# A change to a kernel

A Trainium2 kernel in raw Bass. Each change is traced through the code before it is run; then its result is given, and at the end why.

## The inputs

The reference program's inputs, by name, type and shape:

~~~text
x: float32 [16, 512, 512]
ctx_768: float32 [16, 120, 384]
g_xattn: float32 [1]
g_ffn: float32 [1]
L0_xattn_Wq: float32 [512, 512]
L0_xattn_bq: float32 [512]
L0_xattn_Wk: float32 [384, 512]
L0_xattn_bk: float32 [512]
L0_xattn_Wv: float32 [384, 512]
L0_xattn_bv: float32 [512]
L0_xattn_Wo: float32 [512, 512]
L0_xattn_bo: float32 [512]
L0_ffn_weight_q: int8 [512, 512]
L0_ffn_weight_scale: float32 [512]
L0_ffn_bias: float32 [512]
~~~

## The kernel

This version passes the check below. Parts that the changes do not touch are left out, as marked.

~~~python
from contextlib import ExitStack
import numpy as np
import concourse.bass as bass
from concourse import mybir
ALU = mybir.AluOpType
ACT = mybir.ActivationFunctionType
AX = mybir.AxisListType
F32 = mybir.dt.float32
F32R = mybir.dt.float32r
BF16 = mybir.dt.bfloat16
I8 = mybir.dt.int8
I32 = mybir.dt.int32
P = 128
HEADS = 16
DH = 32
ROWG = P // DH
BANK = 512
QRING = 5
LN_EPS = 1e-5
Q_EPS = 1e-6
Q_MAX = 127.0
MAGIC = 1.5 * 2.0 ** 23
def nth(n, per, k=0):
    return n * per + k + 1
def gated_layer(nc, x, x_t, ctx_t, consts_f32, consts_bf16, consts_pick, g_xattn, g_ffn, wq, bq, wk, bk, wv, bv, wo, bo,
                wq8, w_scale, w_bias, out):
    B, S, D = x.shape
    PAIRS, _, CT, KEYS2 = ctx_t.shape
    KEYS = KEYS2 // 2
    QT = S // P
    DT = D // P
    SCALE = float(DH) ** -0.5
    assert S == BANK and D == BANK and QT == 4 and DT == 4 and HEADS == DT * ROWG and B == 2 * PAIRS and B >= 4
    x_v = x.rearrange("b (t p) d -> b t p d", t=QT)
    out_v = out.rearrange("b (t p) d -> b t p d", t=QT)
    rstd_rows = nc.dram_tensor("rstd_rows", (2, S), F32).ap()
    rstd_v = rstd_rows.rearrange("h (t p) -> h p t", t=QT)
    with ExitStack() as ctx:
        def sb(name, shape, dt=F32):
            return ctx.enter_context(nc.sbuf_tensor(name, shape, dt))
        def ps(name, shape, dt=F32):
            return ctx.enter_context(nc.psum_tensor(name, shape, dt))
        def sem(name):
            return ctx.enter_context(nc.semaphore(name))
# ... lines 45 to 59 left out
        ln_stats, ln_mv = sb("ln_stats", [P, QT, 6]), sb("ln_mv", [P, QT, 2])
# ... lines 61 to 87 left out
        bank_a, bank_b = ps("bank_a", [P, BANK]), ps("bank_b", [P, BANK])
# ... lines 89 to 96 left out
        rstd_stored, rstd_landed = sem("rstd_stored"), sem("rstd_landed")
# ... lines 98 to 106 left out
        rows_ready = sem("rows_ready")
        x_stats, x_mean, x_pool = sem("x_stats"), sem("x_mean"), sem("x_pool")
        x_scaled, xt_hi_done, x_split = sem("x_scaled"), sem("xt_hi_done"), sem("x_split")
        ctx_hi_done, ctx_split = sem("ctx_hi_done"), sem("ctx_split")
        k_done, k_hi_done, k_split = sem("k_done"), sem("k_hi_done"), sem("k_split")
        q_done, q_hi_done, q_split = sem("q_done"), sem("q_hi_done"), sem("q_split")
        v_done, v_ready = sem("v_done"), sem("v_ready")
        a_done, max_done, max_split = sem("a_done"), sem("max_done"), sem("max_split")
        max_turned, max_copied = sem("max_turned"), sem("max_copied")
# ... lines 116 to 118 left out
        xb_ready = sem("xb_ready")
        proj_done, x1_ready = sem("proj_done"), sem("x1_ready")
        x1_stats, x1_mean, x1_pool = sem("x1_stats"), sem("x1_mean"), sem("x1_pool")
        cen_ready, amax_done, q_steps = sem("cen_ready"), sem("amax_done"), sem("q_steps")
# ... lines 123 to 132 left out
        REST = 5
        PAIR = 2 * DT
        STRIPS = [slice(r * DH, (r + 1) * DH) for r in range(ROWG)]
        def is_batch(n):
            return 0 <= n < B
        def keys_of(n):
            return slice((n % 2) * KEYS, (n % 2 + 1) * KEYS)
        def key_tiles(n):
            return n // 2, 2 * (n % 2), 2 * (n % 2) + 1
        def ring(n, j):
            return (n * DT + j) % QRING
        def x1_of(n):
            return x1 if n < B - 1 else xt
        def flat(tile):
            return tile[:].rearrange("p c n -> p (c n)")
        @block.sync
        def _(sp):
            def load(landed, dst, src):
                sp.dma_start(dst, src).then_inc(landed, 16)
            def rows(w):
                return w.rearrange("(c p) n -> p c n", p=P)
            def load_x(n, t):
                if n > 1 or t >= 2:
                    sp.wait_ge(x_stats, nth(n, QT, t) - 2)
                load(x_landed[t % 2], x_in[:, t % 2], x_v[n, t])
            def load_xt(n):
                if n > 0:
                    sp.wait_ge(x_split, nth(n - 1, DT, 3))
                load(xt_landed, xt[:], x_t[n])
            def store_rstd(n):
                sp.wait_ge(x_pool, nth(n, 2, 1))
                sp.dma_start(rstd_v[n % 2], ln_rstd[:], allow_slow_non_contiguous=True).then_inc(rstd_stored, 16)
            def load_rstd(n):
                sp.wait_ge(rstd_stored, 16 * (n + 1))
                if n > 0:
                    sp.wait_ge(x_scaled, nth(n - 1, DT, 3))
                load(rstd_landed, rstd_b[:], rstd_rows[n % 2].partition_broadcast(P))
            def load_residual(n, t):
                if n == B - 1:
                    sp.wait_ge(x_split, nth(n, DT, 3))
                elif n > 0:
                    sp.wait_ge(out_stored[t], 16 * n)
                else:
                    sp.wait_ge(wk_lo_done, CT)
                    sp.wait_ge(wq_mean, 1)
                load(r_landed[t] if n < B - 1 else last_landed[t], x1_of(n)[:, t], x_v[n, t])
            def load_ctx(pair):
                if pair > 0:
                    sp.wait_ge(ctx_split, pair)
                load(ctx_landed, ctx_sb[:], ctx_t[pair])
            def store(n, t):
                sp.wait_ge(out_ready, nth(n, QT, t))
                sp.dma_start(out_v[n, t], x1_of(n)[:, t]).then_inc(out_stored[t], 16)
            for t in range(QT):
                load(x0_landed[t], x0_stage[:, t], x_v[0, t])
            load(wq_landed, wq_stage[:], rows(wq))
            load_xt(0)
            load(bq_landed, bq_c[:], bq)
            load(bv_landed, bv_r[:], bv.partition_broadcast(P))
            load_x(1, 0)
            load_x(1, 1)
            store_rstd(0)
            load_rstd(0)
            load(ident_landed, ident_f[:], consts_f32)
            sp.wait_ge(x_stats, nth(0, QT, 3))
            load(wo_landed, wo_stage[:], rows(wo))
            load_x(1, 2)
            load_x(1, 3)
            sp.wait_ge(wq_lo_done, DT)
            load(wv_landed, wv_stage, rows(wv))
            store_rstd(1)
            load_xt(1)
            load_rstd(1)
            load(rest_landed, u_sb[:].bitcast(I32), rows(wq8))
            load(rest_landed, gbo_r[:], bo.partition_broadcast(P))
            load(rest_landed, gws_r[:], w_scale.partition_broadcast(P))
            load(rest_landed, gbias_r[:], w_bias.partition_broadcast(P))
            load(rest_landed, ident_b[:], consts_bf16)
            load_ctx(1)
            load_x(2, 0)
            load_x(2, 1)
            load_x(2, 2)
            load_x(2, 3)
            def step(i):
                e, m, n, f = i - 2, i - 1, i + 2, i + 3
                if is_batch(n):
                    load_xt(n)
                    store_rstd(n)
                if is_batch(e):
                    store(e, 1)
                if is_batch(n):
                    load_rstd(n)
                if is_batch(f):
                    load_x(f, 0)
                    load_x(f, 1)
                if is_batch(m):
                    load_residual(m, 1)
                if is_batch(e):
                    store(e, 2)
                if is_batch(m):
                    load_residual(m, 2)
                if is_batch(f):
                    load_x(f, 2)
                if is_batch(e):
                    store(e, 3)
                if is_batch(n) and n % 2 == 0 and n // 2 + 1 < PAIRS:
                    load_ctx(n // 2 + 1)
                if is_batch(f):
                    load_x(f, 3)
                if is_batch(m):
                    load_residual(m, 3)
                    store(m, 0)
                if i < B - 1:
                    load_residual(i, 0)
            for i in range(0, B):
                if i == B - 1:
                    for t in range(QT):
                        load_residual(i, t)
                step(i)
            for t in range(1, QT):
                store(B - 2, t)
            for t in range(QT):
                store(B - 1, t)
            for t in range(QT):
                sp.wait_ge(out_stored[t], 16 * B)
        @block.tensor
        def _(pe):
            PASSES = 3
            def three(out_ap, stat, mov, first=True, last=True):
                for p, (a, b) in enumerate(((0, 0), (0, 1), (1, 0))):
                    ins = pe.matmul(out_ap, stat[a], mov[b], start=first and p == 0, stop=last and p == PASSES - 1)
                return ins
            def project_q(n, j, bank):
                cols = slice(j * P, (j + 1) * P)
                for c in range(DT):
                    if j == 0:
                        pe.wait_ge(x_split, nth(n, DT, c))
                        if n == 0:
                            pe.wait_ge(wq_lo_done, c + 1)
                    ins = three(bank[:], (wq_hi[:, c, cols], wq_lo[:, c, cols]), (xt_hi[:, c], xt_lo[:, c]),
                                c == 0, c == DT - 1)
                ins.then_inc(q_done, 1)
            def project_k(pair, j, bank):
                pe.wait_ge(ctx_split, pair + 1)
                cols = slice(j * P, (j + 1) * P)
                for c in range(CT):
                    ins = three(bank[:, 0:KEYS2], (wk_hi[:, c, cols], wk_lo[:, c, cols]), (ctx_hi[:, c], ctx_lo[:, c]),
                                c == 0, c == CT - 1)
                ins.then_inc(k_done, 1)
            def project_v(n, bank):
                pe.wait_ge(ctx_split, n // 2 + 1)
                for c in range(CT):
                    ins = three(bank[0:KEYS, :], (ctx_hi[:, c, keys_of(n)], ctx_lo[:, c, keys_of(n)]),
                                (wv_hi[:, c], wv_lo[:, c]), c == 0, c == CT - 1)
                ins.then_inc(v_done, 1)
            def scores_by_query(n, j):
                pe.wait_ge(q_split, nth(n, DT, j))
                pe.wait_ge(k_split, nth(n // 2, DT, j))
                q = (q_hi, q_lo)
                k = (k_hi[n // 2 % 2], k_lo[n // 2 % 2])
                for t in range(QT):
                    for p, (a, b) in enumerate(((0, 0), (1, 0), (0, 1))):
                        for r in range(ROWG):
                            ins = pe.matmul(scores[:, r, t * KEYS:(t + 1) * KEYS],
                                            q[a][STRIPS[r], ring(n, j), t * P:(t + 1) * P],
                                            k[b][STRIPS[r], j, keys_of(n)], start=p == 0, stop=p == PASSES - 1)
                ins.then_inc(a_done, 1)
            def turn_max(n, bank):
                pe.wait_ge(max_split, nth(n, 2, 1))
                for t in range(QT):
                    ins = pe.transpose(bank[:, t * P:(t + 1) * P],
                                       neg_max[:, t * ROWG:(t + 1) * ROWG].rearrange("p r c -> p (r c)").bitcast(F32),
                                       ident_f[:])
                ins.then_inc(max_turned, 1)
            def scores_by_key(i, j):
                q = (q_hi, q_lo)
                k = (k_hi[i // 2 % 2], k_lo[i // 2 % 2])
                for p, (a, b) in enumerate(((0, 0), (0, 1), (1, 0))):
                    for r in range(ROWG):
                        pe.matmul(scores[0:KEYS, r], k[a][STRIPS[r], j, keys_of(i)], q[b][STRIPS[r], ring(i, j)],
                                  start=p == 0, stop=False)
                for r in range(ROWG):
                    rows = slice(r * DH, r * DH + PAIR)
                    ins = pe.matmul(scores[0:KEYS, r], pick[rows, j:j + 1].broadcast_to([PAIR, KEYS]), neg_max_t[rows],
                                    start=False, stop=True)
                ins.then_inc(s_done, 1)
            def attend(i, j):
                pe.wait_ge(p_ready, nth(i, DT, j))
                if i > 0 or j > 0:
                    pe.wait_ge(o_norm, nth(i, DT, j) - 1)
                for r in range(ROWG):
                    h = slice((j * ROWG + r) * DH, (j * ROWG + r + 1) * DH)
                    pe.matmul(pv_ps[STRIPS[r], :], v_sb[i % 3][0:KEYS, h], probs[0:KEYS, r], start=True, stop=True)
                for r in range(ROWG):
                    ins = pe.matmul(sum_ps[STRIPS[r], :], ones_f[0:KEYS, :], probs[0:KEYS, r], start=True, stop=True)
                ins.then_inc(pv_done, 1)
            def project_o(m, t, bank):
                toks = slice(t * P, (t + 1) * P)
                for c in range(DT):
                    ins = three(bank[:], (o_hi[:, c, toks], o_lo[:, c, toks]), (wo_hi[:, c], wo_lo[:, c]),
                                c == 0, c == DT - 1)
                ins.then_inc(proj_done, 1)
            def turn_z(m, h, bank):
                turned = bank[:].bitcast(BF16)
                for t in (2 * h, 2 * h + 1):
                    pe.wait_ge(z_ready, nth(m, QT, t))
                    for c in range(DT):
                        at = (t % 2) * D + c * P
                        ins = pe.transpose(turned[:, at:at + P], z_b[t % 2][:, c * P:(c + 1) * P], ident_b[:])
                ins.then_inc(z_turned, 1)
            def quantised_layer(m, t, bank):
                pe.wait_ge(zt_ready, nth(m, 2, t // 2))
                for c in range(DT):
                    ins = pe.matmul(bank[:], zt[:, t % 2, c], w8_b[:, c], start=c == 0, stop=c == DT - 1)
                ins.then_inc(ffn_done, 1)
            def step(i):
                e, m, b, n = i - 2, i - 1, i + 1, i + 2
                pair, k0, k1 = key_tiles(n)
                pe.wait_ge(max_copied, nth(i, 1))
                scores_by_key(i, 0)
                if is_batch(m):
                    pe.wait_ge(o_split, nth(m, DT, 3))
                    if is_batch(b):
                        pe.wait_ge(q_split, nth(b, DT, 0))
                    else:
                        pe.wait_ge(x1_ready, nth(e, QT, 3))
                    project_o(m, 0, bank_a)
                pe.wait_ge(v_ready, nth(i, 1))
                if is_batch(e):
                    pe.wait_ge(u_ready, nth(e, QT, 1))
                attend(i, 0)
                if is_batch(e):
                    turn_z(e, 1, bank_b)
                if is_batch(b):
                    scores_by_query(b, 0)
                    if is_batch(e):
                        pe.wait_ge(zt_ready, nth(e, 2, 1))
                    project_q(b, 1, bank_b)
                if is_batch(e):
                    pe.wait_ge(x1_ready, nth(m, QT, 0))
                    quantised_layer(e, 2, bank_a)
                if is_batch(b):
                    pe.wait_ge(max_done, nth(b, DT, 0))
                scores_by_key(i, 1)
                if is_batch(e):
                    if is_batch(b):
                        pe.wait_ge(q_split, nth(b, DT, 1))
                    quantised_layer(e, 3, bank_b)
                if is_batch(m):
                    if is_batch(e):
                        pe.wait_ge(u_ready, nth(e, QT, 2))
                    else:
                        pe.wait_ge(x1_ready, nth(m, QT, 0))
                    project_o(m, 1, bank_a)
                attend(i, 1)
                if is_batch(n):
                    if is_batch(e):
                        pe.wait_ge(u_ready, nth(e, QT, 3))
                    else:
                        pe.wait_ge(q_split, nth(b, DT, 1))
                    project_k(pair, k0, bank_b)
                if is_batch(b):
                    scores_by_query(b, 1)
                if is_batch(n):
                    if is_batch(m):
                        pe.wait_ge(x1_ready, nth(m, QT, 1))
                    else:
                        pe.wait_ge(q_split, nth(b, DT, 0))
                    project_k(pair, k1, bank_a)
                if is_batch(b):
                    if is_batch(n):
                        pe.wait_ge(k_split, nth(pair, DT, k0))
                    else:
                        pe.wait_ge(u_ready, nth(e, QT, 3))
                    project_q(b, 2, bank_b)
                if is_batch(b):
                    pe.wait_ge(max_done, nth(b, DT, 1))
                else:
                    pe.wait_ge(p_ready, nth(i, DT, 1))
                scores_by_key(i, 2)
                if is_batch(m):
                    if is_batch(n):
                        pe.wait_ge(k_split, nth(pair, DT, k1))
                    else:
                        pe.wait_ge(x1_ready, nth(m, QT, 1))
                    project_o(m, 2, bank_a)
                attend(i, 2)
                if is_batch(m):
                    if is_batch(b):
                        pe.wait_ge(q_split, nth(b, DT, 2))
                    else:
                        pe.wait_ge(u_ready, nth(e, QT, 3))
                    turn_z(m, 0, bank_b)
                if is_batch(b):
                    scores_by_query(b, 2)
                    if is_batch(m):
                        pe.wait_ge(zt_ready, nth(m, 2, 0))
                    else:
                        pe.wait_ge(q_split, nth(b, DT, 2))
                    project_q(b, 3, bank_b)
                if is_batch(m):
                    pe.wait_ge(x1_ready, nth(m, QT, 2))
                    quantised_layer(m, 0, bank_a)
                if is_batch(b):
                    pe.wait_ge(max_done, nth(b, DT, 2))
                else:
                    pe.wait_ge(p_ready, nth(i, DT, 2))
                scores_by_key(i, 3)
                if is_batch(m):
                    pe.wait_ge(u_ready, nth(m, QT, 0))
                    project_o(m, 3, bank_a)
                attend(i, 3)
                if is_batch(b):
                    scores_by_query(b, 3)
                if is_batch(n):
                    pe.wait_ge(q_split, nth(b, DT, 3))
                    project_v(n, bank_b)
                    if is_batch(m):
                        pe.wait_ge(x1_ready, nth(m, QT, 3))
                    else:
                        pe.wait_ge(k_split, nth(pair, DT, k1))
                    project_q(n, 0, bank_a)
                if is_batch(b):
                    if is_batch(n):
                        pe.wait_ge(v_ready, nth(n, 1))
                    else:
                        pe.wait_ge(q_split, nth(b, DT, 3))
                    turn_max(b, bank_b)
                if is_batch(m):
                    pe.wait_ge(o_norm, nth(i, DT, 3))
                    quantised_layer(m, 1, pv_ps)
            pe.wait_ge(consts_ready, 4)
            pe.wait_ge(wq_landed, 16)
            for c in range(DT):
                ins = pe.matmul(pv_ps[:], mean_of, wq_stage[:, c], start=c == 0, stop=c == DT - 1)
            ins.then_inc(wq_mean, 1)
            pe.wait_ge(wk_lo_done, CT)
            for j in range(DT):
                project_k(0, j, scores[:, j])
            project_q(0, 0, bank_a)
            project_q(0, 1, bank_b)
            scores_by_query(0, 0)
            project_q(0, 2, sum_ps)
            pe.wait_ge(max_done, nth(0, DT, 0))
            scores_by_query(0, 1)
            pe.wait_ge(wq_centred, DT)
            project_q(0, 3, pv_ps)
            pe.wait_ge(max_done, nth(0, DT, 1))
            scores_by_query(0, 2)
            pe.wait_ge(wv_lo_done, CT)
            project_v(0, bank_a)
            pe.wait_ge(q_split, nth(0, DT, 1))
            project_v(1, bank_b)
            pe.wait_ge(max_done, nth(0, DT, 2))
            scores_by_query(0, 3)
            pe.wait_ge(v_ready, nth(0, 1))
            project_q(1, 0, bank_a)
            pe.wait_ge(v_ready, nth(1, 1))
            pe.wait_ge(ident_landed, 16)
            turn_max(0, bank_b)
            pe.wait_ge(pick_ready, 1)
            step(0)
# ... lines 495 to 505 left out
            project_o(m, 2, scores[:, 2])
            pe.wait_ge(x1_ready, nth(e, QT, 3))
            quantised_layer(e, 2, bank_a)
            project_o(m, 3, scores[:, 3])
# ... lines 510 to 521 left out
        def _(act):
            def load(landed, dst, src):
                act.dma_start(dst, src).then_inc(landed, 16)
            def high_x(n, c):
                act.wait_ge(x_scaled, nth(n, DT, c))
                if n > 0:
                    act.wait_ge(q_done, nth(n - 1, DT, 3))
                act.activation(xt_hi[:, c], xt[:, c], ACT.Copy).then_inc(xt_hi_done, 1)
            def high_ctx(pair):
                act.wait_ge(ctx_landed, 16 * (pair + 1))
                if pair > 0:
                    act.wait_ge(v_done, nth(2 * pair - 1, 1))
                act.activation(flat(ctx_hi), flat(ctx_sb), ACT.Copy).then_inc(ctx_hi_done, 1)
            def high_k(pair, j, bank):
                act.wait_ge(k_done, nth(pair, DT, j))
                act.activation(k_hi[pair % 2][:, j], bank[:, 0:KEYS2], ACT.Identity,
                               bias=bk_c[:, j:j + 1]).then_inc(k_hi_done, 1)
            def high_q(n, j, bank):
                act.wait_ge(q_done, nth(n, DT, j))
                act.activation(q_hi[:, ring(n, j)], bank[:], ACT.Identity, bias=bq_c[:, j:j + 1]).then_inc(q_hi_done, 1)
            def copy_max(n, bank):
                act.wait_ge(max_turned, nth(n, 1))
                act.activation(neg_max_t[:], bank[:], ACT.Copy).then_inc(max_copied, 1)
            def exponentials(i, j):
                act.wait_ge(s_done, nth(i, DT, j))
                if i > 0 or j > 0:
                    act.wait_ge(pv_done, nth(i, DT, j) - 1)
                act.activation(probs[0:KEYS], scores[0:KEYS], ACT.Exp, scale=SCALE).then_inc(p_ready, 1)
            def log_sums(i, j):
                act.wait_ge(pv_done, nth(i, DT, j))
                if i > 0 or j > 0:
                    act.wait_ge(o_norm, nth(i, DT, j) - 1)
                act.activation(inv_sum[:], sum_ps[:], ACT.Ln).then_inc(log_done, 1)
            def invert_sums(i, j):
                act.wait_ge(log_done, nth(i, DT, j))
                act.activation(inv_sum[:], inv_sum[:], ACT.Exp, scale=-1.0).then_inc(inv_ready, 1)
            def high_o(i, j):
                act.wait_ge(o_norm, nth(i, DT, j))
                if i > 0:
                    act.wait_ge(proj_done, nth(i - 1, QT, 3))
                act.activation(o_hi[:, j], on[:, j], ACT.Copy).then_inc(o_hi_done, 1)
            def centre(m, t):
                act.wait_ge(x1_mean, nth(m, QT, t))
                if m > 0 or t >= 2:
                    act.wait_ge(z_ready, nth(m, QT, t) - 2)
                act.activation(cen[t % 2][:], x1_of(m)[:, t], ACT.Identity, scale=-1.0,
                               bias=x1_mv[:, t, 0:1]).then_inc(cen_ready, 1)
            def integers(m, t):
                act.wait_ge(scaled, nth(m, QT, t))
                if m > 0 or t >= 2:
                    act.wait_ge(z_turned, nth(m, 2, t // 2) - 1)
                act.activation(z_b[t % 2][:], cen[t % 2][:], ACT.Copy, bias=-MAGIC).then_inc(z_ready, 1)
            def copy_zt(m, h, bank):
                act.wait_ge(z_turned, nth(m, 2, h))
                if m > 0 or h > 0:
                    act.wait_ge(ffn_done, nth(m, QT, 2 * h) - 1)
                act.activation(zt[:].rearrange("p t c s -> p (t c s)"), bank[:].bitcast(BF16), ACT.Copy).then_inc(zt_ready, 1)
            def step(i):
                e, m, b, n = i - 2, i - 1, i + 1, i + 2
                pair, k0, k1 = key_tiles(n)
                exponentials(i, 0)
                if is_batch(n) and n % 2 == 0:
                    high_ctx(n // 2)
                if is_batch(m):
                    centre(m, 0)
                log_sums(i, 0)
                if is_batch(e):
                    copy_zt(e, 1, bank_b)
                invert_sums(i, 0)
                if is_batch(b):
                    high_q(b, 1, bank_b)
                exponentials(i, 1)
                if is_batch(m):
                    centre(m, 1)
                log_sums(i, 1)
                invert_sums(i, 1)
                if is_batch(n):
                    high_k(pair, k0, bank_b)
                    high_k(pair, k1, bank_a)
                if is_batch(m):
                    integers(m, 0)
                    integers(m, 1)
                if is_batch(b):
                    high_q(b, 2, bank_b)
                exponentials(i, 2)
                if is_batch(m):
                    centre(m, 2)
                log_sums(i, 2)
                if is_batch(m):
                    copy_zt(m, 0, bank_b)
                invert_sums(i, 2)
                if is_batch(b):
                    high_q(b, 3, bank_b)
                if is_batch(n):
                    for c in range(DT):
                        high_x(n, c)
                exponentials(i, 3)
                high_o(i, 0)
                high_o(i, 1)
                if is_batch(m):
                    centre(m, 3)
                log_sums(i, 3)
                invert_sums(i, 3)
                high_o(i, 2)
                high_o(i, 3)
                if is_batch(m):
                    integers(m, 2)
                    integers(m, 3)
                if is_batch(n):
                    high_q(n, 0, bank_a)
                if is_batch(b):
                    copy_max(b, bank_b)
            load(gates_landed, gates[:, 0:1], g_xattn.partition_broadcast(P))
            load(gates_landed, gates[:, 1:2], g_ffn.partition_broadcast(P))
            load(wk_landed, wk_stage, wk.rearrange("(c p) n -> p c n", p=P))
            load(ctx_landed, ctx_sb[:], ctx_t[0])
            load(bk_landed, bk_c[:], bk)
            load(picks_landed, picks[:], consts_pick)
            act.wait_ge(gates_landed, 32)
            act.activation(gates[:], gates[:], ACT.Tanh).then_inc(gates_ready, 1)
            act.preload_act_table_set("natural_log_exp_and_others")
            act.wait_ge(wk_landed, 16)
            for c in range(CT):
                act.activation(wk_hi[:, c], wk_stage[:, c], ACT.Copy).then_inc(wk_hi_done, 1)
            high_ctx(0)
            for c in range(DT):
                act.wait_ge(wq_centred, c + 1)
                act.activation(wq_hi[:, c], wq_stage[:, c], ACT.Copy).then_inc(wq_hi_done, 1)
            act.wait_ge(bk_landed, 16)
            for j in range(DT):
                high_k(0, j, scores[:, j])
            act.wait_ge(picks_landed, 16)
            act.activation(pick[:], picks[:], ACT.Copy).then_inc(pick_ready, 1)
            for c in range(DT):
                high_x(0, c)
            act.wait_ge(bq_landed, 16)
            high_q(0, 0, bank_a)
            high_q(0, 1, bank_b)
            high_q(0, 2, sum_ps)
            act.wait_ge(wv_landed, 16)
            for c in range(CT):
                act.activation(wv_hi[:, c], wv_stage[:, c], ACT.Copy).then_inc(wv_hi_done, 1)
            high_q(0, 3, pv_ps)
            for c in range(DT):
                high_x(1, c)
            act.wait_ge(wo_gated, 1)
            act.activation(flat(wo_hi), flat(wo_stage), ACT.Copy).then_inc(wo_hi_done, 1)
            high_q(1, 0, bank_a)
            copy_max(0, bank_b)
            act.wait_ge(wv_lo_done, CT)
            for i in range(0, B):
                if i == 1:
                    act.wait_ge(wo_lo_done, 1)
                step(i)
            e, m = B - 2, B - 1
            centre(m, 0)
            copy_zt(e, 1, bank_b)
            centre(m, 1)
            integers(m, 0)
            integers(m, 1)
            centre(m, 2)
            copy_zt(m, 0, bank_b)
            centre(m, 3)
            integers(m, 2)
            integers(m, 3)
            copy_zt(m, 1, scores[:, 0])
        @block.vector
        def _(dve):
            def x_statistics(n, t):
                if n == 0:
                    dve.wait_ge(x0_landed[t], 16)
                    tile = x0_stage[:, t]
                else:
                    dve.wait_ge(x_landed[t % 2], 16 * (2 * (n - 1) + t // 2 + 1))
                    tile = x_in[:, t % 2]
                dve.bn_stats(ln_stats[:, t], tile).then_inc(x_stats, 1)
                dve.wait_ge(x_stats, nth(n, QT, t))
                dve.bn_aggr(ln_mv[:, t], ln_stats[:, t]).then_inc(x_mean, 1)
            def low_x(n, c):
                dve.wait_ge(xt_hi_done, nth(n, DT, c))
                dve.tensor_tensor(xt_lo[:, c], xt[:, c], xt_hi[:, c].bitcast(F32), ALU.subtract).then_inc(x_split, 1)
            def low_ctx(pair):
                dve.wait_ge(ctx_hi_done, pair + 1)
                dve.tensor_tensor(flat(ctx_lo), flat(ctx_sb), flat(ctx_hi).bitcast(F32), ALU.subtract).then_inc(ctx_split, 1)
            def low_k(pair, j, bank):
                dve.wait_ge(k_hi_done, nth(pair, DT, j))
                dve.scalar_tensor_tensor(out=k_lo[pair % 2][:, j], in0=bank[:, 0:KEYS2], scalar=bk_c[:, j:j + 1],
                                         in1=k_hi[pair % 2][:, j].bitcast(F32), op0=ALU.add,
                                         op1=ALU.subtract).then_inc(k_split, 1)
            def low_q(n, j, bank):
                dve.wait_ge(q_hi_done, nth(n, DT, j))
                dve.scalar_tensor_tensor(out=q_lo[:, ring(n, j)], in0=bank[:], scalar=bq_c[:, j:j + 1],
                                         in1=q_hi[:, ring(n, j)].bitcast(F32), op0=ALU.add,
                                         op1=ALU.subtract).then_inc(q_split, 1)
            def bias_v(n, bank):
                dve.wait_ge(v_done, nth(n, 1))
                dve.tensor_tensor(v_sb[n % 3][0:KEYS], bank[0:KEYS], bv_r[0:KEYS], ALU.add).then_inc(v_ready, 1)
            def maxima(n, j):
                if j == 0 and n > 0:
                    dve.wait_ge(max_split, nth(n - 1, 2, 1))
                dve.wait_ge(a_done, nth(n, DT, j))
                dve.tensor_reduce(row_max[:].rearrange("p (t r) j -> p r t j", r=ROWG)[:, :, :, j],
                                  scores[:, :, 0:QT * KEYS].rearrange("p r (t k) -> p r t k", t=QT),
                                  AX.X, ALU.max).then_inc(max_done, 1)
            def split_max(n):
                dve.wait_ge(max_done, nth(n, DT, 3))
                dve.tensor_scalar(neg_max[:, :, 0:DT], row_max[:], -1.0, None, ALU.mult).then_inc(max_split, 1)
                dve.wait_ge(max_split, nth(n, 2, 0))
                dve.scalar_tensor_tensor(out=neg_max[:, :, DT:PAIR], in0=row_max[:], scalar=-1.0,
                                         in1=neg_max[:, :, 0:DT].bitcast(F32), op0=ALU.mult,
                                         op1=ALU.subtract).then_inc(max_split, 1)
            def normalise_o(i, j):
                dve.wait_ge(inv_ready, nth(i, DT, j))
                if i > 0:
                    dve.wait_ge(o_split, nth(i - 1, DT, j))
                dve.tensor_tensor(on[:, j], pv_ps[:], inv_sum[:], ALU.mult).then_inc(o_norm, 1)
            def residual(m, t, bank):
                dve.wait_ge(proj_done, nth(m, QT, t))
                dve.wait_ge(xb_ready, nth(m, QT, t))
                dve.tensor_tensor(x1_of(m)[:, t], bank[:], x1_of(m)[:, t], ALU.add).then_inc(x1_ready, 1)
            def x1_statistics(m, t):
                dve.wait_ge(x1_ready, nth(m, QT, t))
                dve.bn_stats(x1_stat[:, t], x1_of(m)[:, t]).then_inc(x1_stats, 1)
                dve.wait_ge(x1_stats, nth(m, QT, t))
                dve.bn_aggr(x1_mv[:, t], x1_stat[:, t]).then_inc(x1_mean, 1)
            def quant_max(m, t):
                dve.wait_ge(cen_ready, nth(m, QT, t))
                dve.tensor_reduce(q_amax[:, t:t + 1], cen[t % 2][:], AX.X, ALU.max,
                                  apply_absolute_value=True).then_inc(amax_done, 1)
            def quant_factors(m, h):
                two = slice(2 * h, 2 * h + 2)
                dve.wait_ge(amax_done, nth(m, QT, 2 * h + 1))
                dve.wait_ge(x1_pool, nth(m, 4, 2 * h + 1))
                dve.tensor_tensor(q_top[:, two], q_amax[:, two], x1_rstd[:, two], ALU.mult).then_inc(q_steps, 1)
                dve.wait_ge(q_steps, nth(m, 8, 4 * h))
                dve.tensor_scalar(q_xs[:, two], q_top[:, two], Q_EPS, 1.0 / Q_MAX, ALU.max,
                                  ALU.mult).then_inc(q_steps, 1)
                dve.wait_ge(q_steps, nth(m, 8, 4 * h + 1))
                dve.reciprocal(q_rec[:, two], q_xs[:, two]).then_inc(q_steps, 1)
                dve.wait_ge(q_steps, nth(m, 8, 4 * h + 2))
                dve.scalar_tensor_tensor(out=q_mul[:, two], in0=q_rec[:, two], scalar=-1.0, in1=x1_rstd[:, two],
                                         op0=ALU.mult, op1=ALU.mult).then_inc(q_steps, 1)
            def quant_round(m, t):
                dve.wait_ge(q_steps, nth(m, 8, 4 * (t // 2) + 3))
                dve.tensor_scalar(cen[t % 2][:], cen[t % 2][:], q_mul[:, t:t + 1], MAGIC, ALU.mult,
                                  ALU.add).then_inc(scaled, 1)
            def dequantise(m, t, bank):
                dve.wait_ge(ffn_done, nth(m, QT, t))
                if m > 0 or t > 0:
                    dve.wait_ge(out_ready, nth(m, QT, t) - 1)
                dve.scalar_tensor_tensor(out=u_sb[:], in0=bank[:], scalar=q_xs[:, t:t + 1], in1=gws_r[:],
                                         op0=ALU.mult, op1=ALU.mult).then_inc(u_ready, 1)
            def step(i):
                e, m, b, n, f = i - 2, i - 1, i + 1, i + 2, i + 3
                pair, k0, k1 = key_tiles(n)
                if is_batch(b):
                    low_q(b, 0, bank_a)
                if is_batch(e):
                    dequantise(e, 1, pv_ps)
                if is_batch(n) and n % 2 == 0:
                    low_ctx(n // 2)
                if is_batch(f):
                    x_statistics(f, 0)
                if is_batch(m):
                    residual(m, 0, bank_a)
                    x1_statistics(m, 0)
                if is_batch(b):
                    maxima(b, 0)
                normalise_o(i, 0)
                if is_batch(b):
                    low_q(b, 1, bank_b)
                if is_batch(e):
                    dequantise(e, 2, bank_a)
                if is_batch(f):
                    x_statistics(f, 1)
                if is_batch(e):
                    dequantise(e, 3, bank_b)
                if is_batch(m):
                    residual(m, 1, bank_a)
                    x1_statistics(m, 1)
                    quant_max(m, 0)
                    quant_max(m, 1)
                    quant_factors(m, 0)
                if is_batch(n):
                    low_k(pair, k0, bank_b)
                if is_batch(b):
                    maxima(b, 1)
                if is_batch(n):
                    low_k(pair, k1, bank_a)
                normalise_o(i, 1)
                if is_batch(m):
                    quant_round(m, 0)
                    quant_round(m, 1)
                if is_batch(b):
                    low_q(b, 2, bank_b)
                if is_batch(f):
                    x_statistics(f, 2)
                if is_batch(m):
                    residual(m, 2, bank_a)
                    x1_statistics(m, 2)
                    quant_max(m, 2)
                if is_batch(b):
                    maxima(b, 2)
                normalise_o(i, 2)
                if is_batch(b):
                    low_q(b, 3, bank_b)
                if is_batch(m):
                    dequantise(m, 0, bank_a)
                if is_batch(n):
                    for c in range(DT):
                        low_x(n, c)
                if is_batch(f):
                    x_statistics(f, 3)
                if is_batch(m):
                    residual(m, 3, bank_a)
                    x1_statistics(m, 3)
                    quant_max(m, 3)
                if is_batch(b):
                    maxima(b, 3)
                    split_max(b)
                normalise_o(i, 3)
                if is_batch(n):
                    bias_v(n, bank_b)
                if is_batch(m):
                    quant_factors(m, 1)
                    quant_round(m, 2)
                    quant_round(m, 3)
            dve.memset(half_neg[:], -0.5).then_inc(consts_ready, 1)
            dve.memset(mean_of, 1.0 / D).then_inc(consts_ready, 1)
            dve.memset(ones_f[:], 1.0).then_inc(consts_ready, 1)
            dve.memset(neg_max[:].bitcast(F32), 0.0).then_inc(consts_ready, 1)
            for t in range(QT):
                x_statistics(0, t)
            low_ctx(0)
            dve.wait_ge(wq_mean, 1)
            for c in range(DT):
                dve.tensor_tensor(wq_stage[:, c], wq_stage[:, c], pv_ps[:], ALU.subtract).then_inc(wq_centred, 1)
            for c in range(DT):
                dve.wait_ge(wq_hi_done, c + 1)
                dve.tensor_tensor(wq_lo[:, c], wq_stage[:, c], wq_hi[:, c].bitcast(F32), ALU.subtract).then_inc(wq_lo_done, 1)
            dve.wait_ge(bk_landed, 16)
            for j in range(DT):
                low_k(0, j, scores[:, j])
            for c in range(DT):
                low_x(0, c)
            for t in range(QT):
                x_statistics(1, t)
            dve.wait_ge(bq_landed, 16)
            low_q(0, 0, bank_a)
            low_q(0, 1, bank_b)
            maxima(0, 0)
            low_q(0, 2, sum_ps)
            dve.wait_ge(gates_ready, 1)
            dve.wait_ge(wo_landed, 16)
            dve.tensor_scalar(flat(wo_stage), flat(wo_stage), gates[:, 0:1], None, ALU.mult).then_inc(wo_gated, 1)
            maxima(0, 1)
            low_q(0, 3, pv_ps)
            for c in range(DT):
                low_x(1, c)
            maxima(0, 2)
            dve.wait_ge(bv_landed, 16)
            bias_v(0, bank_a)
            bias_v(1, bank_b)
            for t in range(QT):
                x_statistics(2, t)
            maxima(0, 3)
            split_max(0)
            dve.wait_ge(rest_landed, 16 * REST)
            dve.tensor_scalar(gbo_r[:], gbo_r[:], gates[:, 0:1], None, ALU.mult)
            dve.tensor_scalar(gws_r[:], gws_r[:], gates[:, 1:2], None, ALU.mult)
            dve.tensor_scalar(gbias_r[:], gbias_r[:], gates[:, 1:2], None, ALU.mult)
            dve.tensor_copy(flat(w8_b), w8_stage).then_inc(rows_ready, 1)
            dve.wait_ge(rows_ready, 1)
            dve.wait_ge(wo_lo_done, 1)
            for i in range(0, B):
                step(i)
            e, m = B - 2, B - 1
            dequantise(e, 1, pv_ps)
            residual(m, 0, scores[:, 0])
            x1_statistics(m, 0)
            residual(m, 1, scores[:, 1])
            x1_statistics(m, 1)
            quant_max(m, 0)
            dequantise(e, 2, bank_a)
            quant_max(m, 1)
            residual(m, 2, scores[:, 2])
            x1_statistics(m, 2)
            quant_factors(m, 0)
            quant_round(m, 0)
            quant_round(m, 1)
            dequantise(e, 3, sum_ps)
            residual(m, 3, scores[:, 3])
            x1_statistics(m, 3)
            quant_max(m, 2)
            quant_max(m, 3)
            quant_factors(m, 1)
            quant_round(m, 2)
            quant_round(m, 3)
            dequantise(m, 0, bank_a)
            dequantise(m, 1, pv_ps)
            dequantise(m, 2, bank_a)
            dequantise(m, 3, sum_ps)
        @block.gpsimd
        def _(pool):
            def x_rstds(n):
                pool.wait_ge(x_mean, nth(n, QT, 3))
                if n > 0:
                    pool.wait_ge(rstd_stored, 16 * n)
                pool.tensor_scalar(ln_var[:], ln_mv[:, :, 1], LN_EPS, 1.0, ALU.add, ALU.mult).then_inc(x_pool, 1)
                pool.wait_ge(x_pool, nth(n, 2, 0))
                pool.tensor_tensor(ln_rstd[:], ln_var[:], half_neg[:], ALU.pow).then_inc(x_pool, 1)
            def scale_x(n, c):
                pool.wait_ge(rstd_landed, 16 * (n + 1))
                pool.wait_ge(xt_landed, 16 * (n + 1))
                pool.tensor_tensor(xt[:, c], xt[:, c], rstd_b[:], ALU.mult).then_inc(x_scaled, 1)
            def x1_rstds(m, h):
                two = slice(2 * h, 2 * h + 2)
                pool.wait_ge(x1_mean, nth(m, QT, 2 * h + 1))
                pool.tensor_scalar(x1_var[:, two], x1_mv[:, two, 1], LN_EPS, 1.0, ALU.add, ALU.mult).then_inc(x1_pool, 1)
                pool.wait_ge(x1_pool, nth(m, 4, 2 * h))
                pool.tensor_tensor(x1_rstd[:, two], x1_var[:, two], half_neg[:, two], ALU.pow).then_inc(x1_pool, 1)
            def bias_x(n, t):
                if n < B - 1:
                    pool.wait_ge(r_landed[t], 16 * (n + 1))
                else:
                    pool.wait_ge(last_landed[t], 16)
                pool.tensor_tensor(x1_of(n)[:, t], x1_of(n)[:, t], gbo_r[:], ALU.add).then_inc(xb_ready, 1)
            def low_o(i, j):
                pool.wait_ge(o_hi_done, nth(i, DT, j))
                pool.tensor_tensor(o_lo[:, j], on[:, j], o_hi[:, j].bitcast(F32), ALU.subtract).then_inc(o_split, 1)
            def bias_x1(m, t):
                pool.wait_ge(cen_ready, nth(m, QT, t))
                pool.tensor_tensor(x1_of(m)[:, t], x1_of(m)[:, t], gbias_r[:], ALU.add).then_inc(x1b_ready, 1)
            def add_out(m, t):
                pool.wait_ge(x1b_ready, nth(m, QT, t))
                pool.wait_ge(u_ready, nth(m, QT, t))
                pool.tensor_tensor(x1_of(m)[:, t], x1_of(m)[:, t], u_sb[:], ALU.add).then_inc(out_ready, 1)
            def step(i):
                e, m, n, f = i - 2, i - 1, i + 2, i + 3
                if is_batch(e):
                    add_out(e, 1)
                if is_batch(n):
                    scale_x(n, 0)
                    scale_x(n, 1)
                if is_batch(m):
                    bias_x1(m, 0)
                    bias_x(m, 1)
                if is_batch(e):
                    add_out(e, 2)
                    add_out(e, 3)
                if is_batch(m):
                    x1_rstds(m, 0)
                    bias_x1(m, 1)
                    bias_x(m, 2)
                if is_batch(n):
                    scale_x(n, 2)
                    scale_x(n, 3)
                if is_batch(m):
                    bias_x(m, 3)
                    bias_x1(m, 2)
                    add_out(m, 0)
                low_o(i, 0)
                low_o(i, 1)
                if is_batch(m):
                    x1_rstds(m, 1)
                low_o(i, 2)
                if is_batch(m):
                    bias_x1(m, 3)
                if is_batch(f):
                    x_rstds(f)
                low_o(i, 3)
                if i < B - 1:
                    bias_x(i, 0)
                else:
                    for t in range(QT):
                        bias_x(i, t)
# ... lines 998 to 1028 left out
def kernel(x, ctx_768, g_xattn, g_ffn, L0_xattn_Wq, L0_xattn_bq, L0_xattn_Wk, L0_xattn_bk, L0_xattn_Wv, L0_xattn_bv,
# ... lines 1030 to 1033 left out
    def c(a):
        return np.ascontiguousarray(a)
    x, ctx_768 = np.asarray(x), np.asarray(ctx_768)
    B, KEYS, DC = ctx_768.shape
    DT = x.shape[2] // P
    ctx_t = c(ctx_768.reshape(B // 2, 2, KEYS, DC // P, P).transpose(0, 4, 3, 1, 2).reshape(B // 2, P, DC // P, 2 * KEYS))
    x_t = c(x.reshape(B, x.shape[1], DT, P).transpose(0, 3, 2, 1))
    def columns(v):
        return c(np.asarray(v).reshape(-1, P).T)
    arrays = dict(
        x=c(x), x_t=x_t, ctx_t=ctx_t, consts_f32=np.eye(P, dtype=np.float32), consts_bf16=np.eye(P, dtype=ml_dtypes.bfloat16),
        consts_pick=np.tile(np.eye(DT, dtype=np.float32), (P // DT, 1)),
# ... lines 1046 to 1050 left out
    aps = {n: nc.dram_tensor(f"in_{n}", a.shape, mybir.dt.from_np(a.dtype), kind="ExternalInput").ap()
           for n, a in arrays.items()}
    aps["out"] = nc.dram_tensor("out_x", x.shape, F32, kind="ExternalOutput").ap()
# ... lines 1054 to 1057 left out
~~~

## The check

Each version is built for the chip and then run in the instruction-level simulator with its race detector on. The run must end, and the outputs must be finite and agree with the reference within bounds. A version can fail by a data race, a semaphore race, a deadlock, NaN or inf, wrong values, a read of memory that it has not written, or a refusal by the build. The simulator fills memory that was never written with NaN and refuses most reads of bytes that still belong to an earlier tile. The race detector takes semaphore waits and drains, with what follows from them, as order. Queue order serves between TensorE's matmuls and transposes, except in the row-tile case below; on another engine it does not order a compute instruction's write after an earlier compute instruction's read, whatever the distance. It also counts as data races, when nothing orders them, two engines on one PSUM bank and 32-partition quadrant, reads included; two matmuls from different row tiles of one tiling mode into one bank and quadrant; and two Pool instructions in which different Q7 cores both read or both write the same 16 partitions, the cores being counted from each operand's start partition. A wait on an engine's compute instruction covers its earlier compute instructions. Most reads of SBUF or PSUM bytes last written under another tensor's name are refused, padding included.

## Change 1, to the kernel above

~~~diff
--- before.py
+++ after.py
@@ -215,16 +215,16 @@
             load_x(2, 3)
             def step(i):
                 e, m, n, f = i - 2, i - 1, i + 2, i + 3
-                if is_batch(n):
-                    load_xt(n)
-                    store_rstd(n)
-                if is_batch(e):
-                    store(e, 1)
-                if is_batch(n):
-                    load_rstd(n)
                 if is_batch(f):
                     load_x(f, 0)
                     load_x(f, 1)
+                if is_batch(n):
+                    store_rstd(n)
+                    load_xt(n)
+                if is_batch(e):
+                    store(e, 1)
+                if is_batch(n):
+                    load_rstd(n)
                 if is_batch(m):
                     load_residual(m, 1)
                 if is_batch(e):
@@ -582,11 +582,11 @@
                 exponentials(i, 0)
                 if is_batch(n) and n % 2 == 0:
                     high_ctx(n // 2)
+                if is_batch(e):
+                    copy_zt(e, 1, bank_b)
                 if is_batch(m):
                     centre(m, 0)
                 log_sums(i, 0)
-                if is_batch(e):
-                    copy_zt(e, 1, bank_b)
                 invert_sums(i, 0)
                 if is_batch(b):
                     high_q(b, 1, bank_b)
@@ -605,10 +605,9 @@
                     high_q(b, 2, bank_b)
                 exponentials(i, 2)
                 if is_batch(m):
+                    copy_zt(m, 0, bank_b)
                     centre(m, 2)
                 log_sums(i, 2)
-                if is_batch(m):
-                    copy_zt(m, 0, bank_b)
                 invert_sums(i, 2)
                 if is_batch(b):
                     high_q(b, 3, bank_b)
~~~

### Trace

1. Hunks.
   - SP `step`: `load_x(f, 0)` and `load_x(f, 1)` move to the front, and `store_rstd(n)` moves ahead of `load_xt(n)`. This touches x_in, ln_rstd, rstd_rows, xt, x_landed, rstd_stored and xt_landed.
   - ACT `step`: `copy_zt(e, 1, bank_b)` moves ahead of `centre(m, 0)` and `log_sums(i, 0)`. This touches bank_b, zt and zt_ready.
   - ACT `step`: `copy_zt(m, 0, bank_b)` moves ahead of `centre(m, 2)` and `log_sums(i, 2)`. Same objects.

2. Can the early `load_x` stall SP in a cycle? It waits `nth(f, QT, t) - 2`. At i=0, f=3 gives 11 and 12, which are x_statistics(2,2) and (2,3) in the DVE prologue. Their loads are issued before SP `step`. At i=1, f=4 gives 15 and 16, which are x_statistics(3,2) and (3,3) in DVE step 0; their loads are late in SP step 0. In general the producer is DVE step i-1. The old order already had `store_rstd(n)` ahead, waiting on x_rstds(n), which needs `x_mean` of (n,3), later than both counts. No stronger wait has moved forward. At the end, i ≥ B-3 drops these loads.

3. Is an x_in slot overwritten early? Each load still carries its own x_stats wait for the bn_stats that read the slot, and that bn_stats had waited for the slot's previous landing. x_landed[0] and x_landed[1] therefore each have one load in flight, so the Trainium skill's DMA page warning about two DMAs sharing a semaphore does not apply.

4. `store_rstd(n)` loses the preceding x_split wait inside load_xt(n). It writes `rstd_v[n % 2]`, the half that load_rstd(n-2) read. Is that read complete? SP earlier executed load_rstd(n-1), whose `sp.wait_ge(x_scaled, nth(n - 2, DT, 3))` follows Pool's `rstd_landed` wait for 16*(n-1). For n=2 this is x_scaled ≥ 4, after rstd_landed ≥ 16. For n=3 it is 8, after 32. The DRAM read is closed. The prior write is covered by rstd_stored in load_rstd. load_rstd(n-1) also waited for 16*n, so rstd_stored increments do not overlap. Pool rewrites ln_rstd only after `rstd_stored, 16 * n`.

5. Does delaying `load_xt(n)` behind x_pool create a cycle? x_rstds(n) runs in Pool step i-1, while scale_x(n,0), the first consumer, is in Pool step i. Before x_rstds(n), Pool step i-1 needs only residuals, stores and low_o work fed by SP step i-1. The printed dependencies show none on xt(n). load_xt retains x_split(n-1,3), hence its overwrite order, and precedes load_rstd(n) as before. Pool prologue lines are left out; the later-batch code supplies this order, and n=2 used the same x_pool wait already.

6. First ACT move, at i=2, e=0: copy_zt waits z_turned ≥ 2 and `ffn_done` ≥ 2. The second is from quantised_layer(0,1,pv_ps), end of PE step 1. turn_z(0,1) follows attend(2,0), which needs p_ready=9 from exponentials(2,0), still ahead on ACT. Its o_norm=8 is from DVE step 1. PE also needs q_split(3,0), v_ready(2) and u_ready(0,1); DVE reaches dequantise(0,1) before any need for centre(1,0). z_ready=4 came from ACT step 1. No edge returns to centre(1,0) or log_sums(2,0).

7. Could Pool close a cycle because cen_ready(m,0) is later? `bias_x1(m, 0)` does block add_out(e,2), but the first copy needs only u_ready(e,1), whose out_ready(e,0) is from Pool step i-1. That direction closes.

8. Second ACT move, i=1, m=0: turn_z(0,0) needs attend(1,2), q_split(2,2) and z_ready=2. exponentials(1,2), high_q(2,2) and both integers calls precede it on ACT. attend(1,2) needs o_norm=6, from normalise_o(1,1), whose inv_ready is earlier. DVE may stop at quant_max(0,2) for cen_ready=3, but low_q(2,2) is before it. For i=B-1 the substitute wait is u_ready(e,3). That needs add_out(e,2), hence cen_ready(m,0), already issued earlier on ACT.

9. Does either copy overwrite zt or collide in bank_b? For h=1 the ffn wait covers layer (m,1); for h=0 it covers the previous batch's layer 3. Both run before the respective turn. bank_b's reading starts after z_turned, and PE's next use waits zt_ready. Prior readers are ordered by max_copied, q_split or u_ready(e,3).

10. Do moved centres and logs lose order? centre keeps x1_mean and z_ready waits, which protect cen against old integers. log_sums keeps pv_done and o_norm; sum_ps cannot be rewritten until attend's o_norm wait. No operand form or allocation changes, and zt_ready still increments in PE's expected order.

11. The riskiest new access is store_rstd(n) over the old DRAM half, closed by `sp.wait_ge(x_scaled, nth(n - 1, DT, 3))` in the preceding load_rstd. The ACT moves also have all producers upstream. The forecast is a pass, with modest uncertainty over the left-out Pool prologue.

Verdict before the run: it passes the check (chance of passing: 93 in 100).

### Result

The version failed with a data race.

~~~text
RaceCondition: Single-core race (core 0)
WRITE(ln_mv) without proper synchronization with prior op READ(ln_mv) which is Pool instruction #34, but this WRITE is only synchronized with Pool instructions through #30.
Prior Instruction I-12578 :  PL TensorScalarPtr wait:S[rstd_stored]>=48 out=[dt.float32@ln_var_set:[[4, 128], [1, 4]]] in=[dt.float32@ln_mv_set+1:[[8, 128], [2, 4]], 0.00001, 1] op0=AluOpType.add reverse0=False op1=AluOpType.mult reverse1=False apply_transpose=False is_tensor_scalar_addr=False is_scalar_tensor_tensor=False is_tensor_tensor_scan=False negate_second_output=False  update:S[x_pool]++1
Current Instruction I-10464 : DVE BNStatsAggregate wait:S[x_stats]>=17 out=[dt.float32@ln_mv_set:[[8, 128], [1, 2]]] in=[dt.float32@ln_stats_set:[[24, 128], [1, 6]]]  update:S[x_mean]++1
~~~

## Trying a fix

The current DVE instruction waits `x_stats` >= 17, so it is `bn_aggr` of `x_statistics(4, 0)`. The prior Pool instruction #34 waits `rstd_stored` >= 48 = 16 * 3, so it is the read of `ln_mv` in `x_rstds(3)`. Its `x_mean` wait orders that read after batch 3's writes, but nothing on DVE orders batch 4's write after the read. Formerly SP ran `store_rstd(3)`, with its `x_pool` wait, before `load_x(4, 0)`, and `x_landed` carried that order to DVE. Moving `load_x(f, 0)` ahead of `store_rstd(n)` removed it. DVE must see the first `x_pool` increment of batch n - 1 before its first `bn_aggr` of batch n. A direct wait there covers later tiles too and leaves the moved loads early; the same slip threatens every later batch.

~~~diff
--- before.py
+++ after.py
@@ -696,4 +696,6 @@
                 dve.bn_stats(ln_stats[:, t], tile).then_inc(x_stats, 1)
                 dve.wait_ge(x_stats, nth(n, QT, t))
+                if n > 0 and t == 0:
+                    dve.wait_ge(x_pool, nth(n - 1, 2, 0))
                 dve.bn_aggr(ln_mv[:, t], ln_stats[:, t]).then_inc(x_mean, 1)
             def low_x(n, c):
~~~

For batch 4 the new count is nth(3, 2, 0) = 7, the increment on the very read in the message. The risk is a cycle, but `x_rstds(f - 1)` sits in Pool step i - 1 and needs only step i - 1 work, while the wait is in DVE step i. For batches 1 and 2, `low_x` of the previous batch already follows that `x_pool` count through the rstd load. The ACT moves appear sound, so a hidden second fault is the smaller risk. Chance of passing: 92 in 100.

The patched version passed the check.

The run confirms that the added wait closes the `ln_mv` race and makes no deadlock; the patched version was not run on a chip. It cures the fault, and the moved loads stay early. DVE gives up the freedom to start a batch's first `bn_aggr` before Pool's read; a second copy of `ln_mv` is untried. "`x_rstds(f - 1)` sits in Pool step i - 1" fails at i = 0, where batch 2's call is not in a Pool step. That call is among the Pool lines left out, so for batch 3's wait, `x_pool` 5, the printed code does not exclude a cycle; the run does.

## Why change 1 failed

The deciding rule, from the check, is that only waits and drains, with what follows from them, order a write after another engine's read. Before the change the landing of `load_x(4, 0)`, `x_landed[0]` 112, implied `x_pool` 8. The load's own wait, `x_stats` 15, does not cover the Pool read.

The Trainium skill's architecture page also calls unsynchronised access by independent engines a real hazard. A chip could thus compute batch 3's rstd from batch 4's statistics if Pool ran late enough (not run).

The trace in hindsight. The forecast was wrong. Step 3 asked only whether the moved loads overwrite `x_in`, and passed them on the x_stats wait. It never followed the landing onward to the other buffers that its consumer writes, `ln_stats` and `ln_mv`.

Step 2 held the key fact, that `store_rstd(n)` formerly stood ahead with the later wait, but used it only to rule out a stall. "No stronger wait has moved forward" was true, yet a stronger wait had moved behind the loads. Step 4 checked `ln_rstd` and the DRAM rows, not `ln_mv`, and step 11 named the wrong riskiest access. Step 5's list of what Pool step i-1 needs before `x_rstds(n)` is too short: it omits `scale_x` of batch n - 1 and `x1_rstds`. None of these needs xt(n), so its conclusion stands.

The printed code showed the gap: `dve.bn_aggr(ln_mv[:, t], ln_stats[:, t])` follows waits on x_landed and x_stats alone, while `pool.tensor_scalar(ln_var[:], ln_mv[:, :, 1], LN_EPS, 1.0, ALU.add, ALU.mult)` reads the same tile. The patched version passed with both ACT moves in place, so neither of them had to be taken back.

To carry over. When a DMA load is moved ahead of another wait on its issuing queue, list every buffer that the load's consumer writes and check whether that wait, carried through the landing semaphore, was the only order against reads or writes of it on other engines.
